# A change to a kernel

A Trainium2 kernel in raw Bass. Each change is traced through the code before it is run; then its result is given, and at the end why.

## The inputs

The reference program's inputs, by name, type and shape:

~~~text
x: float32 [4, 512, 512]
fside_BxSx1_0: float32 [4, 512, 1]
cond_2048: float32 [4, 512]
L1_cond_ada_w: float32 [512, 3072]
L1_cond_ada_b: float32 [3072]
L1_cond_qkv_w: float32 [512, 6144]
L1_cond_qkv_b: float32 [6144]
L1_cond_out_w: float32 [2048, 512]
L1_cond_out_b: float32 [512]
L1_cond_ffn_w1: float32 [512, 2048]
L1_cond_ffn_b1: float32 [2048]
L1_cond_ffn_w2: float32 [2048, 512]
L1_cond_ffn_b2: float32 [512]
~~~

## The kernel

This version passes the check below. Parts that the changes do not touch are left out, as marked.

~~~python
from contextlib import ExitStack
import numpy as np
import concourse.bass as bass
from concourse import mybir
F32 = mybir.dt.float32
F32R = mybir.dt.float32r
I32 = mybir.dt.int32
U16 = mybir.dt.uint16
BF16 = mybir.dt.bfloat16
F16 = mybir.dt.float16
ALU = mybir.AluOpType
ACT = mybir.ActivationFunctionType
AX = mybir.AxisListType
P = 128
B, T, D = 4, 512, 512
H, DH = 16, 128
F = 2048
# ... lines 18 to 20 left out
C = D // P
NT = T // P
KC = F // P
# ... lines 24 to 34 left out
ROWS = (slice(0, T // 2), slice(T // 2, T))
Y_PIECES = C + 1
LNS = 3
BANKS = {"out": (7, 4, 5, 6, 7), "mlp_out": (4, 5, 6, 7), "mlp_in": (4, 5, 6, 7, 0, 1, 2, 4, 5, 0, 1, 6, 7, 2, 0, 1)}
def mlp_in_users(bank, before=KC):
    return 1 + max((f for f in range(before) if BANKS["mlp_in"][f] == bank), default=-1)
# ... lines 41 to 47 left out
for _name, _n in (("bq", H), ("bk", H), ("bv", H), ("ob", C), ("b1", KC), ("b2", C),
                  ("ada_b", 6 * C), ("s", B * NT), ("cond", C * B)):
# ... lines 50 to 52 left out
def bisection_slots():
    places = [("out", u, r) for u in range(1, 4) for r in range(4)][2:-4]
    places += [("mlp_in", u, r) for u in range(4) for r in range(4) if (u or r == 3) and (u < 3 or r)]
    places += [("mlp_out", u, r) for u in range(4) for r in range(4)]
    del places[LEVEL - HEAD_STEPS]
    return {place: HEAD_STEPS + n for n, place in enumerate(places[:STEPS - HEAD_STEPS])}
SLOTS = bisection_slots()
# ... lines 60 to 65 stand in the diff
FAR = float(1 << 20)
UNIT = float(2.0 ** -(LEVEL + 1))
HOLD = 7
def places():
    place = {}
# ... lines 71 to 75 left out
    for unit in range(NUNIT):
        for j in range(2):
            place[unit_half(unit, j)] = (unit % 2, j)
# ... lines 79 to 87 left out
def unit_half(unit, j):
    return 22 + j if unit == 0 else NQKV + 2 * unit + j
def rows_half(n):
    at = n - unit_half(8, 0)
# ... lines 92 to 101 left out
PRE = tuple([v_half(1, 0), v_half(1, 1)] + [unit_half(u, j) for u in (6, 7, 8, 9) for j in range(2)])
EARLY = 4
ORDER = [n for n in range(EARLY)] + list(PRE) + [n for n in range(EARLY, NHALF) if n not in PRE]
AT = {n: k for k, n in enumerate(ORDER)}
AHEAD = EARLY + len(PRE)
# ... lines 107 to 110 left out
def mlp_place(n):
    return ("mlp_in", n // 4, n % 4) if n < KC else ("mlp_out", 0, n - KC)
# ... lines 113 to 120 left out
def block_kernel(nc, x, cond, weights, ada_w, cols, out):
    ctx = ExitStack()
    with ctx:
# ... lines 124 to 136 left out
        xm = new("xm", [P, NT, D], F32)
        adj = new("adj", [P, NT, D], F32)
# ... lines 139 to 145 left out
        act_at = room(2 * KC * T * 4)
# ... lines 147 to 159 left out
        gate_row = at("gate_row", [P, 2, D], F32, v_at)
        z = at("z", [P, NT, D], F32, v_at + 8192)
        x2 = at("x2", [P, NT, D], F32, v_at + 16384)
# ... lines 163 to 173 left out
        before = new("before", [P, P], F16)
        ada = new("ada", [P, 6 * C, B], F32)
        ada1 = new("ada1", [P, 2 * C], F32)
        ada2 = new("ada2", [P, 4 * C], F32)
# ... lines 178 to 205 left out
        gates = new("gates", [P, B, 2, C], F32)
# ... lines 207 to 209 left out
        gate_rows = nc.dram_tensor("gate_rows", (B * 2 * C, P), F32, kind="Internal").ap()
        by_rows = weights[unit_half(8, 0):unit_half(8, 0) + 8].rearrange("(u j) p n -> j p u n", j=2)
        bank = [ctx.enter_context(nc.psum_tensor(f"bank{i}", [P, 512], F32)) for i in range(8)]
# ... lines 213 to 232 left out
        zt_done, xt_full, xt_hi, xt_lo = sem("zt_done"), sem("xt_full"), sem("xt_hi"), sem("xt_lo")
# ... lines 234 to 236 left out
        y2_half, y2_tile, gated_ready, rows_saved, row_in = (sem("y2_half"), sem("y2_tile"), sem("gated_ready"),
# ... lines 238 to 247 left out
        y_added, y2_added = sem("y_added"), sem("y2_added")
        out_stored = sem("out_stored")
        waits_met = sem("waits_met")
        STORE_CREDIT = 16
# ... lines 252 to 256 left out
        def wait_apart(eng, signal, value):
            eng.wait_ge(signal, value)
            eng.sem_inc(waits_met, 1)
        desk_saved = [sem(f"desk_saved{i}") for i in range(DESKS)]
        def desk(k):
            turn = (k - EARLY) % DESKS
# ... lines 263 to 272 left out
        def w_wait(eng, b, n):
            if is_first(b) and n in PRE:
                eng.wait_ge(w_in[PLACE[n]], 16 * (w_credit(PLACE[n]) + before_in_place(n, PRE) + 1))
            elif is_first(b):
                eng.wait_ge(w_ready, AT[n] + 1)
            else:
                eng.wait_ge(w_in[PLACE[n]], b * (16 * USES[PLACE[n]]) + 16 * (TURN[n] + 1))
        @block.sync
        def _(sp):
            def save_split(k):
                n = ORDER[k]
                sp.wait_ge(w_ready, k + 1)
                if n in PRE:
# ... lines 286 to 292 stand in the diff
                    by = rows_half(ORDER[k])
                    if by is None:
                        sp.dma_start(wraw[:, k % 2, :], weights[ORDER[k]]).then_inc(raw_in[k % 2], 16)
                    else:
# ... lines 297 to 303 stand in the diff
                sp.wait_ge(w_saved[PLACE[n]], 16 * before_in_place(n, ORDER[:EARLY] + ORDER[AHEAD:]))
                sp.dma_start(w_place(n), scratch[n]).then_inc(w_in[PLACE[n]], 16)
            def load_split(b, n, freed, count):
                wait_apart(sp, freed, count)
                sp.dma_start(w_place(n), scratch[n]).then_inc(w_in[PLACE[n]], 16)
            def load_v(b, q):
# ... lines 310 to 314 left out
            def load_qk(b, h):
                if h >= 2:
                    load_split(b, qk_half(h), k_done, b * H + (h - 1))
                else:
                    load_split(b, qk_half(h), y2_tile, b * OUT_TILES)
            def load_unit_half(b, u, half):
                n = unit_half(u, half)
                if u == 0:
                    load_split(b, n, v_done, b * H + H)
                elif u == 1:
                    load_split(b, n, k_done, b * H + (H - 1 + half))
                elif u in (2, 3) and half == 0:
                    load_split(b, n, pv_done, b * H + (H - 1 + u - 2))
                elif u < 6:
                    load_split(b, n, y_done, b * Y_PIECES + (u - 1 if u < 5 else Y_PIECES))
                elif u < 10:
                    load_split(b, n, f_done, b * KC + 4 * (u - 5))
# ... lines 332 to 336 left out
            def load_x(b):
                sp.dma_start(rank, seq(x_seq, b)).then_inc(xn_in, 16)
                row = cond[b:b + 1, :] if isinstance(b, int) else cond[bass.ds(b, 1), :]
                sp.dma_start(tb[:, :], row.to_broadcast([P, T])).then_inc(tb_in, 16)
            def load_x_again(b):
                sp.dma_start(xr[:, :, :].rearrange("p i d -> p (i d)"), seq(x_seq, b)).then_inc(xr_in, 16)
            def store(b):
# ... lines 344 to 352 stand in the diff
                sp.dma_start(gate_rows, gate_t[:, :]).then_inc(rows_saved, 16)
            def load_gate_row(b):
                wait_apart(sp, y_added, b + 1)
                rows = gate_rows.rearrange("(b k) p -> b (k p)", b=B)
                sp.dma_start(gate_row[:, :, :].rearrange("p k d -> p (k d)"), rows[b:b + 1].to_broadcast([P, 2 * D]))\
                    .then_inc(row_in, 16)
            def first_sequence():
                load_raw(2, AHEAD + 2)
                for k in range(EARLY):
                    save_split(k)
                wait_apart(sp, xm_ready, 1)
                load_x(1)
                save_gate_rows()
                for i in range(DESKS):
                    sp.wait_ge(desk_saved[i], 16 * len(range(i, len(PRE), DESKS)))
                for n in PRE:
                    if n in (v_half(1, 0), v_half(1, 1)):
                        load_ahead(n, v_done, QUAD)
                load_raw(AHEAD + 2, AT[unit_half(3, 0)])
                wait_apart(sp, pt_done, H * NT)
                load_x_again(1)
# ... lines 374 to 380 stand in the diff
                load_gate_row(0)
                load_raw(AT[unit_half(10, 0)] + 2, NHALF)
                save_split(NHALF - 2)
                save_split(NHALF - 1)
                for place in PLACES:
                    sp.wait_ge(w_saved[place], 16 * w_credit(place))
            def sequence(b, last=False):
# ... lines 388 to 391 left out
                if not last:
                    wait_apart(sp, xm_ready, b + 1)
# ... lines 394 to 403 left out
                if not last:
                    wait_apart(sp, pt_done, b * (H * NT) + H * NT)
# ... lines 406 to 414 left out
            sp.sem_inc(out_stored, STORE_CREDIT)
            for place in PLACES:
                sp.sem_inc(w_in[place], 16 * w_credit(place))
            for i in range(NT):
                sp.dma_start(rank[:, i * T:(i + 1) * T], x_seq[0][:, i * T:(i + 1) * T]).then_inc(x0_in[i], 16)
            sp.wait_ge(x0_in[NT - 1], 16)
            load_raw(0, 2)
            for c in range(C):
                sp.dma_start(adaw[:, c, :], ada_w[c * P:(c + 1) * P, :]).then_inc(ada_in, 16)
            load_x_again(0)
            first_sequence()
# ... lines 426 to 434 stand in the diff
            nc.gpsimd.memset(ident[:, :], 0.0).then_inc(ident_zero, 1)
            nc.gpsimd.memset(ones[:, :], 1.0).then_inc(ident_zero, 1)
            nc.gpsimd.memset(minus_half[:, :], -0.5).then_inc(consts_ready, 1)
            nc.gpsimd.memset(big[:, :], BIG).then_inc(consts_ready, 1)
            nc.gpsimd.memset(minus_half_big[:, :], -BIG / 2).then_inc(consts_ready, 1)
# ... lines 440 to 454 left out
            def split_lo(k):
                region, half = PLACE[ORDER[k]]
                span = slice(half * HALF, (half + 1) * HALF)
# ... lines 458 to 467 left out
            def first_rows_lo(b):
                for c in range(C):
                    pool.wait_ge(xt_full, (b * LNS + 2) * C + (c + 1))
                    pool.wait_ge(xt_hi, (b * LNS + 2) * C + (c + 1))
                    nc.gpsimd.tensor_tensor(xT[:, 1, c, ROWS[0]], tmp[:, c, ROWS[0]],
                                            xT[:, 0, c, ROWS[0]].bitcast(F32), ALU.subtract).then_inc(xt_lo0, 1)
            def scale_low():
                nc.gpsimd.tensor_scalar(low[:, :], keys16[:, :, 0], UNIT, None, ALU.mult).then_inc(low_scaled, 1)
            def split_on_desk(k):
                if k == HOLD:
                    wait_apart(pool, cand_ready, LEVEL + 1)
                turn = (k - EARLY) // DESKS
                if turn:
                    pool.wait_ge(desk_saved[(k - EARLY) % DESKS], 16 * turn)
# ... lines 482 to 486 left out
            def finish_modulation():
# ... lines 488 to 490 left out
                nc.gpsimd.tensor_tensor(ada[:, :, :], ada[:, :, :],
                                        ada_b.unsqueeze(2).to_broadcast([P, 6 * C, B]), ALU.add)
                pool.drain()
                for part in (1, 4):
                    nc.gpsimd.tensor_scalar(ada[:, part * C:(part + 1) * C, :], ada[:, part * C:(part + 1) * C, :],
                                            1.0, None, ALU.add)
                pool.drain()
                nc.gpsimd.tensor_copy(ada1[:, :], ada[:, 0:2 * C, 0]).then_inc(ada_ready, 1)
# ... lines 499 to 501 left out
                nc.gpsimd.tensor_tensor(gates[:, :, 1, :], gate2, b2.unsqueeze(1).to_broadcast([P, B, C]), ALU.mult)\
# ... lines 503 to 513 left out
            for k in range(EARLY):
                split_early(k)
            for k in range(EARLY, AHEAD):
# ... lines 517 to 519 left out
            for b in range(1, B):
                if b < B - 1:
# ... lines 522 to 524 left out
        def _(act_e):
# ... lines 526 to 544 left out
                nc.scalar.mul(far_cand[:, :], cand[:, :], -FAR / unit(t, LEVEL)).then_inc(far_ready, 1)
                act_e.wait_ge(far_ready, t * 2 + 1)
                act_e.wait_ge(ties_counted, t + 1)
                nc.scalar.activation(low[:, :], low[:, :], ACT.Identity, bias=far_cand[:, :], scale=FAR / unit(t, LEVEL))\
                    .then_inc(far_ready, 1)
            def ln_root(k, lo=0, hi=NT):
# ... lines 551 to 558 stand in the diff
                    nc.scalar.activation(tmp[:, c, rows], bank[c][:, rows], ACT.Identity,
                                         bias=shift[:, c:c + 1], scale=scale1[:, c:c + 1]).then_inc(xt_full, 1)
            def split_hi(b, n, freed, count):
                if not is_first(b) or AT[n] < AHEAD:
                    return
                region, half = PLACE[n]
                act_e.wait_ge(freed, count)
                k = AT[n]
                if TURN[n]:
                    act_e.wait_ge(w_saved[PLACE[n]], 16 * before_in_place(n, ORDER[:EARLY] + ORDER[AHEAD:]))
# ... lines 569 to 577 left out
            def split_qk(b, h):
                if h >= 2:
                    split_hi(b, qk_half(h), k_done, b * H + (h - 1))
                else:
                    split_hi(b, qk_half(h), y2_tile, b * OUT_TILES)
            def split_unit(b, u, *halves_of_it):
                for half in halves_of_it or (0, 1):
                    n = unit_half(u, half)
                    if u == 0:
                        split_hi(b, n, v_done, b * H + H)
                    elif u == 1:
                        split_hi(b, n, k_done, b * H + H)
                    elif u < 6:
                        split_hi(b, n, y_done, b * Y_PIECES + (u - 1 if u < 5 else Y_PIECES))
                    elif u < 10:
                        split_hi(b, n, f_done, b * KC + 4 * (u - 5))
                    else:
                        split_hi(b, n, y2_half, b * OUT_HALVES + (2 * (u - 10) + half + 1))
            def v_part(b, idx):
                act_e.wait_ge(v_done, b * H + (idx + 1))
                if b and idx == 0:
                    act_e.wait_ge(y2_added, b * OUT_TILES)
                if idx == QUAD:
                    act_e.wait_ge(out_stored, b * 16 + STORE_CREDIT)
                bk = bank[4 + idx] if idx < 4 else bank[7]
                nc.scalar.copy(v[:, (idx // 4) % 2, 0, idx % 4, :], bk[:, :]).then_inc(v_hi, 1)
            def qk_part(b, h):
# ... lines 605 to 609 left out
                nc.scalar.activation(qk[:, 1, 0, :], bank[5 if h else 2][:, :], ACT.Identity,
                                     bias=col("bk", h))\
# ... lines 612 to 639 left out
            def refill(b, h, half):
                if h in (3, 7):
                    split_v(b, h // QUAD + 2, half)
                elif h == 11:
                    split_unit(b, 0, half)
            def sequence(b, last=False):
# ... lines 646 to 664 left out
                next_count(("out", 1, 3))
                split_unit(b, 2, 1)
                for r in range(4):
                    if r % 2 == 0:
                        split_unit(b, 3, r // 2)
# ... lines 670 to 678 stand in the diff
                    next_count(mlp_place(n))
                    f = n - GELU_LAG
                    if f < 0:
                        continue
                    act_e.wait_ge(f_done, b * KC + (f + 1))
                    if f >= 4:
                        act_e.wait_ge(h_lo, b * KC + (f - 3))
                    bk = bank[BANKS["mlp_in"][f]]
                    nc.scalar.activation(tmp[:, f % 4, :], bk[:, :], ACT.Gelu,
                                         bias=col("b1", f)).then_inc(g_done, 1)
                    nc.scalar.activation(act[:, 0, f, :], bk[:, :], ACT.Gelu,
# ... lines 690 to 692 left out
                    elif f % 4 == 1 and f > 4:
                        split_unit(b, 5 + f // 4, 1)
                for u in range(4):
                    for r in range(4):
# ... lines 697 to 700 left out
                        if 4 * u + r >= GELU_LAG:
                            next_count(("mlp_out", u, r))
                        if (u, r) == (0, 2):
                            split_unit(b, 10, 0)
                        elif (u, r) == (1, 2):
                            split_unit(b, 11, 0)
                        elif (u, r) == (2, 0):
                            split_unit(b, 11, 1)
                            if not last:
                                ln_root(b * LNS + LNS + 1)
                        elif not last and (u, r) in ((2, 3), (3, 1)):
                            split_v(b + 1, 0, u - 2)
                if not last:
                    ln_hi(b * LNS + LNS + 1, ada1[:, 0:C], ada1[:, C:2 * C])
# ... lines 715 to 723 left out
            act_e.wait_ge(ada_done, 1)
            nc.scalar.copy(ada[:, :, :].rearrange("p m b -> p (m b)"), bank[0][:, 0:6 * C * B]).then_inc(ada_raw, 1)
            ln_root(0, 0, NT // 2)
            act_e.wait_ge(ada_ready, 1)
            act_e.wait_ge(gates_turned, 1)
# ... lines 729 to 736 stand in the diff
                sequence(b)
            sequence(B - 1, last=True)
        @block.vector
        def _(dve):
            V = nc.vector
            def count(t, step):
                end = count_split(t)
                src = keys16[:, :end, 1] if step < LEVEL else low[:, :end]
                with nc.allow_low_precision(reason=EXACT):
                    V.tensor_scalar(passed_v[:, :end], src, cand[:, :], None, op0=ALU.is_ge, op1=ALU.add,
                                    accum_out=cnt_v[:, :]).then_inc(counted_v, 1)
                if is_t0(t):
                    far = TOP_BIT / (1 << step % LEVEL) / 2 * unit(t, step)
                    V.tensor_scalar(bounds[:, 0:1], cand[:, :], -far, None, ALU.add)
                    V.tensor_scalar(bounds[:, 1:2], cand[:, :], far, None, ALU.add)
# ... lines 752 to 756 left out
            def topk_rowmax(t):
# ... lines 758 to 765 left out
                src = small[:, COLS["s"][0]:COLS["s"][1]].rearrange("p (b i) -> p b i", b=B)
                V.tensor_scalar(scur[:, :], src[:, t, :], float(np.float32(T ** -0.5)), None, ALU.mult)
            def topk_adj(t, lo, hi):
                dve.wait_ge(xexp_done, t * NT + hi)
                V.reciprocal(rinv[:, lo:hi], nxsum[:, lo:hi])
                dve.drain()
                V.tensor_tensor(factor[:, lo:hi], rinv[:, lo:hi], scur[:, lo:hi], ALU.mult)
                dve.drain()
                dve.wait_ge(tb_in, t * 16 + 16)
                for i in range(lo, hi):
                    V.scalar_tensor_tensor(adj[:, i, :], tb[:, :], factor[:, i:i + 1], adj[:, i, :],
                                           ALU.mult, ALU.mult).then_inc(adj_ready, 1)
                dve.drain()
            def topk_keys(t, lo, hi):
                for i in range(lo, hi):
# ... lines 781 to 790 left out
            def topk_move(t, step):
# ... lines 792 to 796 left out
                else:
                    V.tensor_scalar(step_up[:, :], total(step)[:, 0:1], float(KTOP - P * NCOUNT // 2) - 0.5, bit,
                                    ALU.is_gt, ALU.mult)
                    dve.drain()
                    move = V.tensor_scalar(cand[:, :], cand[:, :], step_up[:, :], -bit / 2, ALU.add, ALU.add)
# ... lines 802 to 804 left out
                if step == LEVEL - 1:
                    if is_t0(t):
                        dve.wait_ge(low_scaled, 1)
                        V.scalar_tensor_tensor(low[:, :], keys16[:, :, 1], cand[:, :], low[:, :],
                                               ALU.subtract, ALU.add)
                    else:
                        V.tensor_scalar(low[:, :], keys16[:, :, 1], cand[:, :], float(1 << 17),
                                        ALU.subtract, ALU.mult)
                        dve.drain()
                        V.tensor_tensor(low[:, :], low[:, :], keys16[:, :, 0], ALU.add)
                    dve.drain()
                    start_level(t, step + 1)
                elif step == STEPS - 1:
# ... lines 818 to 841 left out
            def normalise(k, src, parts, lo=0, hi=NT):
                take_moments(lo, hi, parts)
                scale_rows(k, src, lo, hi)
            def take_moments(lo, hi, parts):
                dve.drain()
                for i in range(lo, hi):
                    ins = V.bn_aggr(meanvar[:, i, :], stats[:, i, 0:parts, :].rearrange("p a s -> p (a s)"))
                ins.then_inc(var_ready, 1)
                dve.drain()
                for i in range(lo, hi):
                    V.tensor_scalar(var[:, i:i + 1], meanvar[:, i, 1:2], EPS, None, ALU.add)
                dve.drain()
            def scale_rows(k, src, lo, hi):
                dve.wait_ge(std_ready, k + 1)
                V.reciprocal(rstd[:, lo:hi], std[:, lo:hi])
                dve.drain()
                V.tensor_tensor(newt[:, lo:hi], rstd[:, lo:hi], rstd[:, lo:hi], ALU.mult)
                dve.drain()
                V.scalar_tensor_tensor(newt[:, lo:hi], newt[:, lo:hi], -0.5, var[:, lo:hi], ALU.mult, ALU.mult)
                dve.drain()
                V.scalar_tensor_tensor(rstd[:, lo:hi], newt[:, lo:hi], 1.5, rstd[:, lo:hi], ALU.add, ALU.mult)
                dve.drain()
                for i in range(lo, hi):
                    V.tensor_scalar(z[:, i, :], src[:, i, :], meanvar[:, i, 0:1], rstd[:, i:i + 1],
                                    ALU.subtract, ALU.mult).then_inc(z_ready, 1)
            def modulate_lo(k, rows=slice(0, T), done=xt_lo):
                for c in range(C):
                    dve.wait_ge(xt_full, k * C + (c + 1))
                    dve.wait_ge(xt_hi, k * C + (c + 1))
                    V.tensor_tensor(xT[:, 1, c, rows], tmp[:, c, rows], xT[:, 0, c, rows].bitcast(F32),
                                    ALU.subtract).then_inc(done, 1)
            def v_part(b, idx):
                dve.wait_ge(v_hi, b * H + (idx + 1))
                bk = bank[4 + idx] if idx < 4 else bank[7]
                V.tensor_tensor(v[:, (idx // 4) % 2, 1, idx % 4, :], bk[:, :],
                                v[:, (idx // 4) % 2, 0, idx % 4, :].bitcast(F32), ALU.subtract).then_inc(v_lo, 1)
            def biased_lo(dst, src, bias, hi):
                return V.scalar_tensor_tensor(dst, src, bias, hi.bitcast(F32), ALU.add, ALU.subtract)
            def qk_part(b, h):
# ... lines 881 to 883 left out
                biased_lo(qk[:, 1, 1, :], bank[5 if h else 2][:, :], col("bk", h), qk[:, 1, 0, :]).then_inc(k_lo, 1)
            def topk_under_head(t, h):
                if h == 0:
                    topk_rowmax(t)
                elif h == 1:
                    topk_adj(t, 0, 2)
                elif h == 2:
                    topk_adj(t, 2, NT)
                    topk_keys(t, 0, 1)
                elif h == 3:
                    topk_keys(t, 1, 3)
                elif h == 4:
                    topk_keys(t, 3, NT)
                    start_level(t, 0)
                elif h >= FIRST_TOTAL:
                    count(t, h + 1 - FIRST_TOTAL)
            def head(b, h, last):
                tile = h * NT
                for i in range(NT + 1):
# ... lines 903 to 909 left out
                    if i < NT:
                        V.tensor_scalar(nbias[:, i:i + 1], rowmax[:, i:i + 1], -SCALE, None, ALU.mult)\
                            .then_inc(nbias_ready, 1)
                    if i:
                        V.tensor_scalar(prob[:, i - 1, :], prob[:, i - 1, :], rinv[:, i - 1:i], None, ALU.mult)\
# ... lines 915 to 929 left out
            def gate(gated, u, bias, gates, bk, rows=slice(0, T)):
                V.tensor_scalar(yT[:, u, rows], bk[:, rows], col(bias, u), gates[:, u:u + 1],
                                ALU.add, ALU.mult).then_inc(gated, 1)
            def hidden_lo(b, f):
                dve.wait_ge(h_hi, b * KC + (f + 1))
                V.tensor_tensor(act[:, 1, f, :], tmp[:, f % 4, :], act[:, 0, f, :].bitcast(F32),
                                ALU.subtract).then_inc(h_lo, 1)
            def sequence(b, last=False):
                src = ada[:, 2 * C:6 * C, b] if isinstance(b, int) else \
                    ada[:, 2 * C:6 * C, bass.ds(b, 1)].rearrange("p c a -> p (c a)")
                V.tensor_copy(ada2[:, :], src)
# ... lines 941 to 945 left out
                    head(b, h, last)
                def step_at(place):
                    if not last and place in SLOTS:
                        topk_step(b + 1, SLOTS[place])
                def attn_gate(u, half=0):
# ... lines 951 to 962 stand in the diff
                        V.tensor_tensor(x2[:, i, :], x2[:, i, :], gate_row[:, 1, :], ALU.add)
                    dve.drain()
                def add_back(u, base, bk, lo=0, hi=NT):
                    part = slice(u * P, (u + 1) * P)
                    return V.tensor_tensor(x2[:, lo:hi, part], base[:, lo:hi, part],
                                           bank[bk][:, 0:(hi - lo) * P].rearrange("p (i j) -> p i j", i=hi - lo),
                                           ALU.add)
# ... lines 970 to 985 left out
                attn_add(3, 0)
                dve.drain()
                row_stats(x2, 0, 0, D, range(0, NT // 2))
                normalise(b * LNS + 2, x2, 1, 0, NT // 2)
                attn_gate(3, 1)
                attn_add(3, 1).then_inc(y_added, 1)
                dve.drain()
                row_stats(x2, 0, 0, D, range(NT // 2, NT))
                if is_first(b):
                    modulate_lo(b * LNS + 2, ROWS[0], xt_lo0)
                normalise(b * LNS + 3, x2, 1, NT // 2, NT)
                modulate_lo(b * LNS + 3, ROWS[1])
                V.tensor_tensor(x2[:, :, :].rearrange("p i d -> p (i d)"),
                                x2[:, :, :].rearrange("p i d -> p (i d)"),
                                xm[:, :, :].rearrange("p i d -> p (i d)"), ALU.add)
                dve.drain()
                for n in range(KC + LOW_LAG):
                    step_at(mlp_place(n))
                    if n >= LOW_LAG:
                        hidden_lo(b, n - LOW_LAG)
                for u in range(4):
                    for r in range(4):
                        if 4 * u + r >= LOW_LAG:
                            step_at(("mlp_out", u, r))
                        if not last and ("mlp_out", u, r) == RANK_SLOT:
                            next_modulation(b + 1)
                            topk_mask(b + 1)
                            row_stats(xm, 0, 0, D)
                            normalise(b * LNS + LNS + 1, xm, 1)
                add_gated_bias()
                for t in range(OUT_TILES - 1):
# ... lines 1017 to 1023 stand in the diff
                V.tensor_copy(ada1[:, :], src)
            topk_rowmax(0)
            topk_adj(0, 0, 2)
            topk_adj(0, 2, NT)
            topk_keys(0, 0, NT)
# ... lines 1029 to 1032 left out
            row_stats(xm, 0, 0, D, range(0, NT // 2))
            take_moments(0, NT // 2, 1)
            masked_rows(NT // 2, NT).then_inc(xm_ready, 1)
            scale_rows(0, xm, 0, NT // 2)
            row_stats(xm, 0, 0, D, range(NT // 2, NT))
            normalise(1, xm, 1, NT // 2, NT)
            modulate_lo(0, ROWS[0])
            modulate_lo(1, ROWS[1])
# ... lines 1041 to 1043 left out
            for b in range(1, B - 1):
                sequence(b)
            sequence(B - 1, last=True)
        @block.tensor
        def _(pe):
            def mm3(dst, w_hi_ap, w_lo_ap, x_hi_ap, x_lo_ap, first, last):
                pe.matmul(dst, w_hi_ap, x_hi_ap, start=first, stop=False)
                pe.matmul(dst, w_hi_ap, x_lo_ap, start=False, stop=False)
                return pe.matmul(dst, w_lo_ap, x_hi_ap, start=False, stop=last)
# ... lines 1053 to 1070 left out
            def transpose_z(k, tiles=range(NT), chunks=range(C)):
                for i in tiles:
                    pe.wait_ge(z_ready, k * NT + (i + 1))
                    for c in chunks:
                        ins = pe.transpose(bank[c][:, i * P:(i + 1) * P], z[:, i, c * P:(c + 1) * P], ident[:, :])
                        if i == tiles[-1]:
                            ins.then_inc(zt_done, 1)
            def v_mm(bk, m, c):
                part, rows = slice(c * T, (c + 1) * T), slice(m * P, (m + 1) * P)
                return mm3(bk[:, :], xT[:, 0, c, rows], xT[:, 1, c, rows], w[:, 0, 0, part], w[:, 0, 1, part],
                           c == 0, c == C - 1)
            def first_v_tiles(b):
                for c in range(C):
                    if c % 2 == 0:
                        w_wait(pe, b, v_half(0, c // 2))
                    part = slice(c * T, (c + 1) * T)
                    pe.wait_ge(xt_hi, (b * LNS + 1) * C + (c + 1))
# ... lines 1088 to 1092 left out
                    for m in range(NT - 1):
                        ins = pe.matmul(bank[4 + m][:, :], xT[:, 1, c, m * P:(m + 1) * P], w[:, 0, 0, part],
                                        start=False, stop=c == C - 1)
                        if c == C - 1:
                            ins.then_inc(v_done, 1)
            def v_tiles_by_rows():
                for c in range(C):
                    if c % 2 == 0:
                        w_wait(pe, 0, v_half(0, c // 2))
                    part = slice(c * T, (c + 1) * T)
                    pe.wait_ge(xt_hi, c + 1)
                    for m in range(NT // 2):
                        x_hi = xT[:, 0, c, m * P:(m + 1) * P]
                        pe.matmul(bank[4 + m][:, :], x_hi, w[:, 0, 0, part], start=c == 0, stop=False)
                        pe.matmul(bank[4 + m][:, :], x_hi, w[:, 0, 1, part], start=False, stop=False)
                transpose_z(0, range(NT // 2, NT))
                for c in range(C):
                    part = slice(c * T, (c + 1) * T)
                    pe.wait_ge(xt_lo, c + 1)
                    for m in range(NT // 2):
                        ins = pe.matmul(bank[4 + m][:, :], xT[:, 1, c, m * P:(m + 1) * P], w[:, 0, 0, part],
                                        start=False, stop=c == C - 1)
                        if c == C - 1:
                            ins.then_inc(v_done, 1)
                for c in range(C):
                    pe.wait_ge(xt_hi, C + c + 1)
                    pe.wait_ge(xt_lo, C + c + 1)
                    ins = v_mm(bank[6], NT // 2, c)
                ins.then_inc(v_done, 1)
            def v_tile(b, idx):
# ... lines 1123 to 1125 left out
                for c in range(C):
                    if m == 0 and c % 2 == 0:
                        w_wait(pe, b, v_half(q, c // 2))
                    ins = v_mm(bank[7], m, c)
                ins.then_inc(v_done, 1)
            def qk_proj(b, h):
                w_wait(pe, b, qk_half(h))
                for which, done in ((0, q_done), (1, k_done)):
                    bk = bank[(4 if h else 1) + which]
                    if h == 1:
                        pe.wait_ge(v_lo, b * H + (which + 1))
                    for c in range(C):
                        part = slice((h % 2) * HALF + c * 2 * P + which * P, (h % 2) * HALF + c * 2 * P + which * P + P)
                        ins = mm3(bk[:, :], w[:, 1, 0, part], w[:, 1, 1, part], xT[:, 0, c, :], xT[:, 1, c, :],
                                  c == 0, c == C - 1)
                    ins.then_inc(done, 1)
            def head(b, h, last):
                pe.wait_ge(q_lo, b * H + (h + 1))
                pe.wait_ge(k_lo, b * H + (h + 1))
                for i in range(NT):
                    rows = slice(i * P, (i + 1) * P)
                    mm3(bank[i][:, :], qk[:, 0, 0, rows], qk[:, 0, 1, rows], qk[:, 1, 0, :], qk[:, 1, 1, :],
# ... lines 1148 to 1154 left out
                if h == H - 1:
                    wide(b, "out", 0, 9, KC - 1, y_done)
                    wide(b, "out", 1, 0, 6, y_done)
                pe.wait_ge(prob_ready, b * (H * NT) + (h * NT + NT))
                for j in range(NT):
                    for i in range(NT):
                        ins = pe.transpose(bank[j][:, i * P:(i + 1) * P], prob[:, i, j * P:(j + 1) * P], ident[:, :])
                    ins.then_inc(pt_done, 1)
                if h + QUAD < H:
                    v_tile(b, h + QUAD)
                elif h < H - 1:
# ... lines 1166 to 1174 left out
                for j in range(NT):
                    pe.wait_ge(pt_lo, b * (H * NT) + (h * NT + j + 1))
                    part = slice(m * P, (m + 1) * P)
                    ins = mm3(bank[6][:, :], v[:, q % 2, 0, j, part], v[:, q % 2, 1, j, part],
                              probT[:, 0, j, :], probT[:, 1, j, :], j == 0, j == NT - 1)
                ins.then_inc(pv_done, 1)
            def transpose_back(b, u, gated, back, tiles=range(NT), half=0):
                pe.wait_ge(gated, b * Y_PIECES + (u + 1 + half))
                for i in tiles:
                    bk, at = (BACK_LAST, i - NT // 2) if half else (u, i)
                    ins = pe.transpose(bank[bk][:, at * P:(at + 1) * P], yT[:, u, i * P:(i + 1) * P], ident[:, :])
                ins.then_inc(back, 1)
            def wide(b, phase, u, lo, hi, done, rows=slice(0, T), half=0):
                for kc in range(lo, hi):
                    if kc % 8 == 0:
                        w_wait(pe, b, unit_half(u, kc // 8))
                    if kc >= KC - 2:
                        pe.wait_ge(o_lo, b * H + (kc + 2))
                    part = slice(kc * P, (kc + 1) * P)
                    ins = mm3(bank[BANKS[phase][u + half]][:, rows], w[:, u % 2, 0, part], w[:, u % 2, 1, part],
                              act[:, 0, kc, rows], act[:, 1, kc, rows], kc == 0, kc == KC - 1)
# ... lines 1196 to 1207 stand in the diff
                    for t in range(OUT_TILES):
                        if kc == 0:
                            pe.wait_ge(h_hi, b * KC + mlp_in_users(BANKS["mlp_out"][t]))
                        out_mm(t, kc)
                        ins = out_mm(t, kc + 1)
                        if t == OUT_TILES - 1:
                            ins.then_inc(y2_half, 1)
                        if t % 2:
                            between(b, ("mlp_out", kc // 4, kc % 4 + t // 2), last)
                for half in range(2):
# ... lines 1218 to 1226 stand in the diff
                    return
                if place in SLOTS:
                    take_total(b + 1, SLOTS[place])
                if place == RANK_SLOT:
                    take_ranks(b + 1)
                if place == LN1_SLOT:
                    transpose_z(b * 2 + 2)
            def mlp_in(b, last):
                def mm_hi(f, c, rows):
                    part = slice(c * T + f * P, c * T + (f + 1) * P)
                    pe.matmul(bank[4 + f][:, rows], w[:, 0, 0, part], xT[:, 0, c, rows], start=c == 0, stop=False)
                    pe.matmul(bank[4 + f][:, rows], w[:, 0, 1, part], xT[:, 0, c, rows], start=False, stop=False)
                def mm_lo(f, c, rows):
                    part = slice(c * T + f * P, c * T + (f + 1) * P)
                    return pe.matmul(bank[4 + f][:, rows], w[:, 0, 0, part], xT[:, 1, c, rows], start=False,
                                     stop=c == C - 1)
                def mm(f, c, rows=slice(0, T)):
                    unit = 4 + f // 4
                    part = slice(c * T + (f % 4) * P, c * T + (f % 4 + 1) * P)
                    return mm3(bank[BANKS["mlp_in"][f]][:, rows], w[:, unit % 2, 0, part], w[:, unit % 2, 1, part],
                               xT[:, 0, c, rows], xT[:, 1, c, rows], c == 0, c == C - 1)
                for half in range(2):
                    for c in range(C):
                        if c % 2 == 0:
                            w_wait(pe, b, unit_half(4, c // 2))
                        if not half and c == C - 1:
                            transpose_z(b * 2 + 1, range(NT // 2, NT), range(C - 1))
                        pe.wait_ge(xt_hi, (b * LNS + 2 + half) * C + (c + 1))
                        for f in range(4):
                            if not half and c == 0 and BANKS["mlp_in"][f] == BACK_LAST:
                                pe.wait_ge(y_added, b + 1)
                            mm_hi(f, c, ROWS[half])
                        if not half and c == C - 1:
                            transpose_z(b * 2 + 1, range(NT // 2, NT), range(C - 1, C))
                        if half:
                            pe.wait_ge(xt_lo, (2 * b + 2) * C + (c + 1))
                        else:
                            pe.wait_ge(xt_lo0, b * C + (c + 1))
                        for f in range(4):
                            ins = mm_lo(f, c, ROWS[half])
                            if half and c == C - 1:
                                ins.then_inc(f_done, 1)
                between(b, ("mlp_in", 0, 3), last)
                for f in range(4, KC):
                    if mlp_in_users(BANKS["mlp_in"][f], f):
                        pe.wait_ge(h_hi, b * KC + mlp_in_users(BANKS["mlp_in"][f], f))
                    for c in range(C):
                        if f % 4 == 0 and c % 2 == 0:
                            w_wait(pe, b, unit_half(4 + f // 4, c // 2))
                        ins = mm(f, c)
                    ins.then_inc(f_done, 1)
                    between(b, ("mlp_in", f // 4, f % 4), last)
            def sequence(b, first=False, last=False):
                if first:
                    v_tiles_by_rows()
                else:
                    pe.wait_ge(y2_added, b * OUT_TILES - 1)
                    first_v_tiles(b)
                qk_proj(b, 0)
                if not first:
                    pe.wait_ge(y2_added, b * OUT_TILES)
# ... lines 1288 to 1291 left out
                wide(b, "out", 0, KC - 1, KC, y_done)
                between(b, ("out", 1, 2), last)
                wide(b, "out", 1, 10, KC, y_done)
# ... lines 1295 to 1300 left out
                wide(b, "out", 3, 0, KC, y_done, ROWS[0])
                transpose_back(b, 2, y_gated, y_back)
                wide(b, "out", 3, 0, 2, y_done, ROWS[1], 1)
                transpose_back(b, 3, y_gated, y_back, range(0, NT // 2))
                wide(b, "out", 3, 2, KC, y_done, ROWS[1], 1)
# ... lines 1306 to 1308 left out
                mlp_out(b, last)
            pe.wait_ge(consts_ready, CONSTS)
            c0 = COLS["cond"][0]
            for step in range(STEPS):
# ... lines 1313 to 1316 left out
                if step >= ADA_STEP:
                    m = step - ADA_STEP
                    for c in range(C):
                        ins = pe.matmul(bank[0][:, m * B:(m + 1) * B], adaw[:, c, m * P:(m + 1) * P],
                                        small[:, c0 + c * B:c0 + (c + 1) * B], start=c == 0, stop=c == C - 1)
            ins.then_inc(ada_done, 1)
# ... lines 1323 to 1327 left out
            pe.transpose(bank[4][0:B * 2 * C, 0:P], gates[:, :, :, :].rearrange("p b k c -> p (b k c)"), ident[:, :])\
# ... lines 1329 to 1332 left out
            for b in range(1, B - 1):
                sequence(b)
            sequence(B - 1, last=True)
# ... lines 1336 to 1355 left out
def kernel(x, fside_BxSx1_0, cond_2048, L1_cond_ada_w, L1_cond_ada_b, L1_cond_qkv_w, L1_cond_qkv_b,
# ... lines 1357 to 1363 left out
    def columns(a):
# ... lines 1365 to 1378 left out
~~~

## The check

Each version is built for the chip and then run in the instruction-level simulator with its race detector on. The run must end, and the outputs must be finite and agree with the reference within bounds. A version can fail by a data race, a semaphore race, a deadlock, NaN or inf, wrong values, a read of memory that it has not written, or a refusal by the build. The simulator fills memory that was never written with NaN and refuses most reads of bytes that still belong to an earlier tile.

## Change 1, to the kernel above

~~~diff
--- before.py
+++ after.py
@@ -60,6 +60,7 @@
 OUT_TILES = NT
 BACK_LAST = 7
 OUT_HALVES = 6
+COLUMN_HALVES = (slice(0, D // 2), slice(D // 2, D))
 RANK_SLOT = ("mlp_out", 1, 1)
 LN1_SLOT = ("mlp_out", 3, 2)
 ADA_STEP = 8
@@ -286,7 +287,7 @@
                     sp.dma_start(scratch[n], desk(k).bitcast(F32)).then_inc(desk_saved[(k - EARLY) % DESKS], 16)
                 else:
                     sp.dma_start(scratch[n], w_place(n)).then_inc(w_saved[PLACE[n]], 16)
-            def load_raw(lo, hi):
+            def load_raw(lo, hi, saves=True):
                 for k in range(lo, hi):
                     if k >= 2:
                         sp.wait_ge(w_ready, k - 1)
@@ -297,7 +298,7 @@
                         at = (by[0] % 2 * 4 + 2 * by[1]) * P
                         sp.dma_start(wraw[:, k % 2, :].rearrange("p (u n) -> p u n", u=C),
                                      by_rows[by[0] // 2][:, :, at:at + 2 * P]).then_inc(raw_in[k % 2], 16)
-                    if k >= EARLY + 2:
+                    if k >= EARLY + 2 and saves:
                         save_split(k - 2)
             def load_ahead(n, freed, count):
                 wait_apart(sp, freed, count)
@@ -344,9 +345,9 @@
                 wait_apart(sp, y2_added, (b + 1) * OUT_TILES)
                 sp.dma_start(seq(out_seq, b), x2[:, :, :].rearrange("p i d -> p (i d)"))\
                     .then_inc(out_stored, 16)
-            def store_tile(t):
-                wait_apart(sp, y2_added, (B - 1) * OUT_TILES + t + 1)
-                sp.dma_start(out[B - 1].rearrange("(p i) d -> p i d", p=P)[:, t, :], x2[:, t, :])\
+            def store_tile(t, columns=slice(0, D), half=0):
+                wait_apart(sp, y2_added, (B - 1) * OUT_TILES + t + 1 + half)
+                sp.dma_start(out[B - 1].rearrange("(p i) d -> p i d", p=P)[:, t, columns], x2[:, t, columns])\
                     .then_inc(out_stored, 16)
             def save_gate_rows():
                 wait_apart(sp, gates_copied, 1)
@@ -374,7 +375,10 @@
                 load_raw(AT[unit_half(3, 0)], AT[unit_half(10, 0)])
                 for u in (6, 7, 8, 9):
                     if u == 7:
-                        load_raw(AT[unit_half(10, 0)], AT[unit_half(10, 0)] + 2)
+                        for half in range(2):
+                            save_split(AT[unit_half(5, half)])
+                    elif u == 8:
+                        load_raw(AT[unit_half(10, 0)], AT[unit_half(10, 0)] + 2, saves=False)
                     for half in range(2):
                         load_ahead(unit_half(u, half), f_done, 4 * (u - 5))
                 sp.wait_ge(rows_saved, 16)
@@ -426,9 +430,11 @@
             for b in range(1, B - 1):
                 sequence(b)
             sequence(B - 1, last=True)
-            for t in range(OUT_TILES):
+            for t in range(OUT_TILES - 1):
                 store_tile(t)
-            sp.wait_ge(out_stored, 16 * (B - 1 + OUT_TILES) + STORE_CREDIT)
+            for half, columns in enumerate(COLUMN_HALVES):
+                store_tile(OUT_TILES - 1, columns, half)
+            sp.wait_ge(out_stored, 16 * (B + OUT_TILES) + STORE_CREDIT)
         @block.gpsimd
         def _(pool):
             minus_inf = pool.to_reg(float("-inf"))
@@ -551,8 +557,10 @@
                 act_e.wait_ge(var_ready, k + 1)
                 nc.scalar.activation(std[:, lo:hi], meanvar[:, lo:hi, 1], ACT.Sqrt, bias=eps[:, :])\
                     .then_inc(std_ready, 1)
-            def ln_hi(k, shift, scale1, rows=slice(0, T)):
+            def ln_hi(k, shift, scale1, rows=slice(0, T), root_at=None):
                 for c in range(C):
+                    if c == root_at:
+                        ln_root(k + 1, NT // 2, NT)
                     act_e.wait_ge(zt_done, k * C + (c + 1))
                     nc.scalar.activation(xT[:, 0, c, rows], bank[c][:, rows], ACT.Identity,
                                          bias=shift[:, c:c + 1], scale=scale1[:, c:c + 1]).then_inc(xt_hi, 1)
@@ -670,9 +678,8 @@
                     next_count(("out", 2, r))
                 split_unit(b, 4)
                 ln_root(b * LNS + 2, 0, NT // 2)
-                ln_hi(b * LNS + 2, ada2[:, C:2 * C], ada2[:, 2 * C:3 * C], ROWS[0])
+                ln_hi(b * LNS + 2, ada2[:, C:2 * C], ada2[:, 2 * C:3 * C], ROWS[0], C - 1)
                 split_unit(b, 5, 0)
-                ln_root(b * LNS + 3, NT // 2, NT)
                 ln_hi(b * LNS + 3, ada2[:, C:2 * C], ada2[:, 2 * C:3 * C], ROWS[1])
                 split_unit(b, 5, 1)
                 for n in range(KC + GELU_LAG):
@@ -729,8 +736,7 @@
             nc.scalar.copy(gate_t[:, :], bank[4][0:B * 2 * C, 0:P]).then_inc(gates_copied, 1)
             for i in range(DESKS):
                 act_e.wait_ge(desk_saved[i], 16 * len(range(i, len(PRE), DESKS)))
-            ln_hi(0, ada1[:, 0:C], ada1[:, C:2 * C], ROWS[0])
-            ln_root(1, NT // 2, NT)
+            ln_hi(0, ada1[:, 0:C], ada1[:, C:2 * C], ROWS[0], C // 2)
             ln_hi(1, ada1[:, 0:C], ada1[:, C:2 * C], ROWS[1])
             sequence(0)
             for b in range(1, B - 1):
@@ -951,12 +957,13 @@
                     dve.wait_ge(y_done, b * Y_PIECES + (u + 1 + half))
                     gate(y_gated, u, "ob", ada2[:, 0:C], bank[BANKS["out"][u + half]],
                          ROWS[half] if u == C - 1 else slice(0, T))
-                def mlp_finish(t):
+                def mlp_finish(t, columns=slice(0, D), half=0):
                     bk = bank[BANKS["mlp_out"][t]]
-                    dve.wait_ge(y2_tile, b * OUT_TILES + (t + 1))
-                    V.tensor_tensor(bk[:, :], bk[:, :], gate_row[:, 0, :], ALU.mult)
+                    dve.wait_ge(y2_tile, b * OUT_TILES + (t + 1 + half))
+                    V.tensor_tensor(bk[:, columns], bk[:, columns], gate_row[:, 0, columns], ALU.mult)
                     dve.drain()
-                    V.tensor_tensor(x2[:, t, :], x2[:, t, :], bk[:, :], ALU.add).then_inc(y2_added, 1)
+                    V.tensor_tensor(x2[:, t, columns], x2[:, t, columns], bk[:, columns], ALU.add)\
+                        .then_inc(y2_added, 1)
                 def add_gated_bias():
                     dve.wait_ge(row_in, b * 16 + 16)
                     for i in range(NT):
@@ -1017,7 +1024,10 @@
                     mlp_finish(t)
                 if not last:
                     modulate_lo(b * LNS + LNS + 1)
-                mlp_finish(OUT_TILES - 1)
+                    mlp_finish(OUT_TILES - 1)
+                else:
+                    for half, columns in enumerate(COLUMN_HALVES):
+                        mlp_finish(OUT_TILES - 1, columns, half)
             def next_modulation(t):
                 src = ada[:, 0:2 * C, t] if isinstance(t, int) else \
                     ada[:, 0:2 * C, bass.ds(t, 1)].rearrange("p c a -> p (c a)")
@@ -1196,12 +1206,13 @@
                     if kc == KC - 1:
                         ins.then_inc(done, 1)
             def mlp_out(b, last):
-                def out_mm(t, kc):
+                def out_mm(t, kc, columns=slice(0, D)):
                     region, half = PLACE[unit_half(8 + kc // 4, kc % 4 // 2)]
                     rows = slice(t * P, (t + 1) * P)
                     parts = w[:, region, :, half * HALF:(half + 1) * HALF].rearrange("p a (u k n) -> p a u k n", u=C, k=2)
-                    return mm3(bank[BANKS["mlp_out"][t]][:, :], act[:, 0, kc, rows], act[:, 1, kc, rows],
-                               parts[:, 0, :, kc % 2, :], parts[:, 1, :, kc % 2, :], kc == 0, kc == KC - 1)
+                    chunks = slice(columns.start // P, columns.stop // P)
+                    return mm3(bank[BANKS["mlp_out"][t]][:, columns], act[:, 0, kc, rows], act[:, 1, kc, rows],
+                               parts[:, 0, chunks, kc % 2, :], parts[:, 1, chunks, kc % 2, :], kc == 0, kc == KC - 1)
                 for kc in range(0, KC - 4, 2):
                     w_wait(pe, b, unit_half(8 + kc // 4, kc % 4 // 2))
                     pe.wait_ge(h_lo, b * KC + (kc + 2))
@@ -1218,9 +1229,10 @@
                     w_wait(pe, b, unit_half(11, half))
                 pe.wait_ge(h_lo, b * KC + KC)
                 for t in range(OUT_TILES):
-                    for kc in range(KC - 4, KC):
-                        ins = out_mm(t, kc)
-                    ins.then_inc(y2_tile, 1)
+                    for columns in COLUMN_HALVES if last and t == OUT_TILES - 1 else (slice(0, D),):
+                        for kc in range(KC - 4, KC):
+                            ins = out_mm(t, kc, columns)
+                        ins.then_inc(y2_tile, 1)
                     between(b, ("mlp_out", 3, t), last)
             def between(b, place, last):
                 if last:
~~~

### Trace

1. The diff, in order.
 - `COLUMN_HALVES`: column slices 0:256 and 256:512.
 - `load_raw(..., saves=True)`: the save of k-2 becomes optional.
 - `store_tile`: columns and half; waits `y2_added`, increments `out_stored`.
 - `first_sequence`: at u == 7 it saves the unit 5 halves; at u == 8 it loads raw unit 10 without saves. Touches `wraw`, `scratch`, `w_saved`, `raw_in`.
 - SP tail: the last tile is stored in two pieces; the final wait becomes `16 * (B + OUT_TILES)`.
 - `ln_hi(..., root_at)`: issues `ln_root(k + 1, NT // 2, NT)` before chunk `root_at`. Touches `var_ready`, `std_ready`, `xt_hi`, `xt_full`, banks 0-3.
 - ACT in `sequence`: root_at = C-1 = 3 for k = 3b+2, and the separate `ln_root` is removed. ACT startup: root_at = C//2 = 2 for k = 0.
 - `mlp_finish`: columns and half on `y2_tile`, `y2_added`, bank 7, `x2`.
 - `out_mm` and the last t loop on PE: column halves for the last tile of the last sequence.

2. Saves. `ORDER` after `PRE` is ascending with units 6-9 absent, so AT of unit 5's halves are A-2 and A-1, with A = AT[unit_half(10, 0)]. `load_raw(..., A)` saves up to A-3, which is unit 4 half 1. The new lines save A-2 and A-1. The raw loads for A and A+1 save nothing, and `load_raw(A + 2, NHALF)` saves A and A+1. The last two explicit calls cover NHALF-2 and NHALF-1. Each half is saved once.

3. Is place (1, j) saved before unit 7 lands in it? `load_ahead` waits `w_saved[PLACE[n]]`, and both unit 5 saves are issued just before unit 7's loads. Delaying raw unit 10 past `f_done` 8 blocks nothing in `mlp_in`: ACT splits unit 10 only in the output phase, first at `(u, r) == (0, 2)`. Raw slot reuse keeps `sp.wait_ge(w_ready, k - 1)`. This closes.

4. Store counts, B = 4. Whole stores: 3. Pieces: 3 + 2 = 5. Total 8 = B + OUT_TILES, matching the final wait. `y2_added` reaches 12 + 5 = 17; the halves wait for 16 and 17. `y2_tile` also reaches 17, with DVE waits 13, 14, 15, 16, 17. The counts agree.

5. Column halves on PE: `chunks` is 0:2, then 2:4, so the moving operand has 2*128 = 256 elements, equal to the output width. The last-tile loop covers kc 12..15, so `start` is False and no bits are cleared. Values hold.

6. Is bank 7 shared while split? After columns 0:256 raise `y2_tile` to 16, PE goes on writing bank 7 columns 256:512. DVE, released by `dve.wait_ge(y2_tile, ...)` at 16, runs `V.tensor_tensor(bk[:, columns], bk[:, columns], ...)` on bank 7 columns 0:256. No wait separates them. The Trainium skill's PSUM page says a TensorE write against a VectorE read or write in one bank and quadrant collides even at disjoint columns. This is a bank conflict in the last sequence, b = 3.

7. Startup `ln_hi(0, ..., C // 2)`. Before chunk 2, ACT runs `ln_root(1, 2, 4)`, which waits `var_ready` >= 2. On DVE, `take_moments(0, NT // 2, 1)` gives 1. Then come `masked_rows`, `scale_rows(0, ...)`, which waits `std_ready` 1 from `ln_root(0, 0, NT // 2)`, `row_stats`, and `normalise(1, ...)`, whose moments give 2. None of those printed calls waits on `xt_full`; `modulate_lo(0, ROWS[0])` follows them. This one can progress.

8. A side effect of the earlier root at startup: `std_ready` 2 no longer follows chunk 3's `xt_full` activation. PE's `transpose_z(0, range(NT // 2, NT))` writes bank 3 columns 256:512 after `xt_hi` 4 and `z_ready` 3 and 4. The ACT read of bank 3 columns 0:256 into `tmp` comes after `xt_hi` 4. Nothing printed orders that read before the transposes. The bytes are disjoint and several matmuls lie between, so a conflict is possible rather than certain.

9. Now the MLP norm at b = 0, k = 2. ACT: chunks 0, 1, 2 of `ln_hi(2)` raise `xt_full` to 9, 10, 11, as startup's `ln_hi(0)` and `ln_hi(1)` gave 8. At c = 3, `if c == root_at:` calls `ln_root(3, 2, 4)`, which stands at `act_e.wait_ge(var_ready, k + 1)` with value 4.

10. Who gives `var_ready` its fourth increment? Startup gives 1 and 2. In sequence 0, `normalise(b * LNS + 2, x2, 1, 0, NT // 2)` gives 3. The fourth comes from `take_moments` inside `normalise(b * LNS + 3, x2, 1, NT // 2, NT)`. Between the two DVE has
 `if is_first(b): modulate_lo(b * LNS + 2, ROWS[0], xt_lo0)`.

11. What does that call wait for? `dve.wait_ge(xt_full, k * C + (c + 1))` gives 9, 10, 11 and 12. The first three are met. The value 12 comes only from chunk 3 of `ln_hi(2)`, which ACT reaches only after `ln_root(3)`. So ACT waits for `var_ready` 4, behind DVE's wait for `xt_full` 12, behind ACT's chunk 3. That is a cycle.

12. Could another increment break it? `is_first` is defined in lines left out. PE waits `pe.wait_ge(xt_lo0, b * C + (c + 1))` for b = 0 too. GpSimd's printed `first_rows_lo(b)` computes the same residue, but its calls are in lines left out. The name `is_first`, and the use `w_wait` makes of it for the split weights of `PRE`, fit b = 0 being the first. Nothing printed raises `var_ready` outside `take_moments`, and `xt_full` rises only in `ln_hi`. In the old code ACT finished all four chunks before `ln_root(b * LNS + 3, ...)`, so `xt_full` 12 came first and there was no cycle.

13. Later sequences, b >= 1: DVE skips the guarded call, so `var_ready` can be met before chunk 3. There `transpose_z(b * 2 + 1, ..., range(C - 1, C))` writes bank 3 after only `xt_hi` and `z_ready`, with the second ACT read unordered, as in step 8. These lie behind the cycle.

14. Weighing. The cycle of steps 9-11 is certain on every schedule and falls in sequence 0. The bank 7 conflict of step 6 needs sequence 3, never reached. The startup overlap in bank 3 lies earlier, but touches disjoint bytes and depends on the detector judging banks by order alone. The forecast is that ACT and DVE stop against each other in the first MLP normalisation, with PE, GpSimd and SP then stalled behind them.

Verdict before the run: it deadlocks (chance of passing: 3 in 100).

### Result

The version failed with a data race.

~~~text
PsumBankConflict: PSUM bank conflict (core 0): PE WRITE(bank3) and the earlier Activation READ(bank3) both use PSUM bank 3, partitions 0-31, and nothing orders them: the earlier instruction is Activation instruction #54 and engine PE is only synchronized with Activation instructions through #53.
Prior Instruction I-1213 : ACT Activation out=[dt.float32@tmp_68_set+1536:[[2048, 128], [1, 256]]] in=[dt.float32@bank3_set:[[512, 128], [1, 256]], dt.float32@ada1_78_set+3:[[8, 128], [1, 1]], dt.float32@ada1_78_set+7:[[8, 128], [1, 1]], 0] func=ActivationFunctionType.Identity  update:S[xt_full]++1
Current Instruction I-8589 :  PE Matmult out=[dt.float32@bank3_set+256:[[512, 128], [1, 128]]] in=[dt.float32@ident_73_set:[[128, 128], [1, 128]], dt.float32@z_66_set+1408:[[2048, 128], [1, 128]]] start_tensor_calc=True stop_tensor_calc=True is_transpose=True tile_size=(128, 128) tile_position=(0, 0) 
~~~

## Trying a fix

Step 8: instruction #54 reads bank 3 into tmp+1536, chunk 3; PE's transpose writes bank3+256 from z+1408. Root_at is the slip; PE needs xt_full at both printed transposes (step 13). The same patch also cures step 11's wait cycle and step 6's shared bank 7.

~~~diff
--- before.py
+++ after.py
@@ -959,5 +959,5 @@
                          ROWS[half] if u == C - 1 else slice(0, T))
                 def mlp_finish(t, columns=slice(0, D), half=0):
-                    bk = bank[BANKS["mlp_out"][t]]
+                    bk = bank[3 if half else BANKS["mlp_out"][t]]
                     dve.wait_ge(y2_tile, b * OUT_TILES + (t + 1 + half))
                     V.tensor_tensor(bk[:, columns], bk[:, columns], gate_row[:, 0, columns], ALU.mult)
@@ -999,7 +999,8 @@
                 dve.drain()
                 row_stats(x2, 0, 0, D, range(NT // 2, NT))
+                take_moments(NT // 2, NT, 1)
                 if is_first(b):
                     modulate_lo(b * LNS + 2, ROWS[0], xt_lo0)
-                normalise(b * LNS + 3, x2, 1, NT // 2, NT)
+                scale_rows(b * LNS + 3, x2, NT // 2, NT)
                 modulate_lo(b * LNS + 3, ROWS[1])
                 V.tensor_tensor(x2[:, :, :].rearrange("p i d -> p (i d)"),
@@ -1116,4 +1117,5 @@
                         pe.matmul(bank[4 + m][:, :], x_hi, w[:, 0, 0, part], start=c == 0, stop=False)
                         pe.matmul(bank[4 + m][:, :], x_hi, w[:, 0, 1, part], start=False, stop=False)
+                pe.wait_ge(xt_full, C)
                 transpose_z(0, range(NT // 2, NT))
                 for c in range(C):
@@ -1212,5 +1214,5 @@
                     parts = w[:, region, :, half * HALF:(half + 1) * HALF].rearrange("p a (u k n) -> p a u k n", u=C, k=2)
                     chunks = slice(columns.start // P, columns.stop // P)
-                    return mm3(bank[BANKS["mlp_out"][t]][:, columns], act[:, 0, kc, rows], act[:, 1, kc, rows],
+                    return mm3(bank[3 if columns.start else BANKS["mlp_out"][t]][:, columns], act[:, 0, kc, rows], act[:, 1, kc, rows],
                                parts[:, 0, chunks, kc % 2, :], parts[:, 1, chunks, kc % 2, :], kc == 0, kc == KC - 1)
                 for kc in range(0, KC - 4, 2):
@@ -1220,6 +1222,7 @@
                         if kc == 0:
                             pe.wait_ge(h_hi, b * KC + mlp_in_users(BANKS["mlp_out"][t]))
-                        out_mm(t, kc)
-                        ins = out_mm(t, kc + 1)
+                        for columns in COLUMN_HALVES if last and t == OUT_TILES - 1 else (slice(0, D),):
+                            out_mm(t, kc, columns)
+                            ins = out_mm(t, kc + 1, columns)
                         if t == OUT_TILES - 1:
                             ins.then_inc(y2_half, 1)
@@ -1270,4 +1273,5 @@
                             mm_hi(f, c, ROWS[half])
                         if not half and c == C - 1:
+                            pe.wait_ge(xt_full, (b * LNS + 2) * C + C)
                             transpose_z(b * 2 + 1, range(NT // 2, NT), range(C - 1, C))
                         if half:
~~~

The xt_full waits of 4 and 12b + 12 put ACT's chunk 3 read before both transposes. In sequence 0, var_ready 4 now precedes DVE's wait for xt_full 12. The last tile's second half accumulates in bank 3 throughout, so DVE may use bank 7; xt_lo orders the earlier reads of bank 3. The main risks are a left-out use of bank 3 or another order that the moved root had supplied. A pass is likely. Chance of passing: 85 in 100.

The patched version passed the check.

The run confirms that the six hunks together pass; the patched version was not run on a chip. No run tested a hunk alone, so which hunks cure the wait cycle and bank 7 rests on the printed code. The pair itself is cured. The startup wait also holds the transposes into banks 0 to 2, whose reads by ACT `xt_hi` 4 already orders; it could stand before the bank 3 transposes alone. The column halves stay.

## Why change 1 failed

In the passing kernel `ln_root(1, NT // 2, NT)` followed all four chunks, so `z_ready` 3, which needs `std_ready` 2, also implied that chunk 3's read was complete. With `root_at` at `C // 2` the root stands before chunk 2, so `z_ready` 3 no longer implies it, and PE's wait for `xt_hi` 4 covers only chunk 3's first activation. The Trainium skill's PSUM page gives the deciding rule: conflicts go by bank and quadrant, so disjoint columns do not help. On a chip an overlap would raise `PSUM_COLLISION` and could give wrong data; whether the two would overlap in time was not run.

The trace in hindsight. Step 8 found exactly this pair. Step 14 then set it aside: it "touches disjoint bytes and depends on the detector judging banks by order alone". Step 6 had already cited the rule that disjoint columns in one bank and quadrant still collide, and it was not applied to step 8. That several matmuls lie between is timing, not order: four for c = 3, and the transposes into banks 0 to 2. Startup precedes `sequence(0)`'s MLP norm, so an unordered pair there is met before the cycle of steps 9 to 11.

That cycle follows from the printed waits if `is_first(0)` holds, but the run of the change stopped earlier and never reached it. The patched version lacks it, since `take_moments(NT // 2, NT, 1)` stands before the guarded `modulate_lo`.

The bank 7 conflict of step 6 was not reached either. The patched version lacks it, since the second column half of the last tile accumulates in bank 3. Step 13's overlap is closed by the second wait on `xt_full`.

To carry over. When an instruction whose semaphore chain releases another engine is moved ahead of PSUM accesses, recheck every later access to those banks by another engine that relied on the chain, by bank and quadrant rather than by columns. Rank an unordered pair that the program meets first ahead of a deadlock that lies later in it.
